# Finer interleaving of the attention side work with projections and FFN, and the early layer norm moved to the scalar engine

A Trainium2 kernel in raw Bass for eight cores, reviewed for correctness before it was run.

## The reference

~~~python
import numpy as np
import jax
import jax.numpy as jnp
def _softmax(x, axis=-1):
    return jax.nn.softmax(x, axis=axis)
def _gelu(x):
    return jax.nn.gelu(x, approximate=True)
def _silu(x):
    return jax.nn.silu(x)
def _sigmoid(x):
    return jax.nn.sigmoid(x)
def _layernorm(x, axis=-1, eps=1e-5):
    m = jnp.mean(x, axis=axis, keepdims=True)
    v = jnp.var(x, axis=axis, keepdims=True)
    return (x - m) / jnp.sqrt(v + eps)
def _scatter_add(tgt, idx, src, axis=0):
    return tgt.at[idx].add(src)
def _segment_sum(src, seg, n):
    return jax.ops.segment_sum(src, seg, n)
kernel_name = 'mk_sandwich_d1_jaxref_1024_491c61'
def setup_inputs(seed: int = 0):
    np.random.seed(seed)
    _w = jnp.asarray
    def _L0_attn_setup():
        import jax, jax.numpy as jnp
        import numpy as np
        HEADS = 8
        K_SIZE = 64
        key = jax.random.key(seed)
        k1, k2, k3, k4 = jax.random.split(key, 4)
        B, C, D = (4, 2048, 1024)
        return {'x': jax.random.normal(k1, (B, C, D), dtype=jnp.float32), 'Mq': jax.random.normal(k2, (D, HEADS * K_SIZE), dtype=jnp.float32) * 0.02, 'Mk': jax.random.normal(k3, (D, HEADS * K_SIZE), dtype=jnp.float32) * 0.02, 'Mv': jax.random.normal(k4, (D, 1024), dtype=jnp.float32) * 0.02}
    _L0_attn_in = _L0_attn_setup()
    def _L0_ffn_setup():
        import jax, jax.numpy as jnp
        import numpy as np
        DIM = 1024
        HIDDEN = 3072
        SCALE = 1.0 / 127.0
        def _dequant(w_int, dtype):
            return w_int.astype(dtype) * jnp.asarray(SCALE, dtype)
        key = jax.random.key(seed)
        k_x, k_g, k_u, k_d = jax.random.split(key, 4)
        x = jax.random.normal(k_x, (4, 2048, DIM), dtype=jnp.float32)
        w_gate = jax.random.randint(k_g, (HIDDEN, DIM), -127, 128, dtype=jnp.int32)
        w_up = jax.random.randint(k_u, (HIDDEN, DIM), -127, 128, dtype=jnp.int32)
        w_down = jax.random.randint(k_d, (DIM, HIDDEN), -127, 128, dtype=jnp.int32)
        return {'x': x, 'w_gate': w_gate, 'w_up': w_up, 'w_down': w_down}
    _L0_ffn_in = _L0_ffn_setup()
    _d = {
        "L0_attn_x": _L0_attn_in["x"],
        "L0_attn_Mq": _L0_attn_in["Mq"],
        "L0_attn_Mk": _L0_attn_in["Mk"],
        "L0_attn_Mv": _L0_attn_in["Mv"],
        "L0_ffn_w_gate": _L0_ffn_in["w_gate"],
        "L0_ffn_w_up": _L0_ffn_in["w_up"],
        "L0_ffn_w_down": _L0_ffn_in["w_down"],
    }
    _x0 = _d["L0_attn_x"]
    _d["L0_attn_x"] = jax.random.normal(jax.random.fold_in(jax.random.key(seed), 1), (16, 2048, 1024), dtype=_x0.dtype)
    del _x0
    return _d
def reference(L0_attn_x, L0_attn_Mq, L0_attn_Mk, L0_attn_Mv, L0_ffn_w_gate, L0_ffn_w_up, L0_ffn_w_down):
    def _L0_attn_ref(x, Mq, Mk, Mv):
        import jax, jax.numpy as jnp
        import numpy as np
        HEADS = 8
        K_SIZE = 64
        B, C, _ = x.shape
        H, K = (HEADS, K_SIZE)
        V = Mv.shape[1] // H
        q = (x @ Mq).reshape(B, H, C, K)
        k = (x @ Mk).reshape(B, H, C, K)
        v = (x @ Mv).reshape(B, H, C, V)
        scores = jnp.einsum('bhqk,bhck->bhqc', q, k).reshape(B * H, C, C)
        att = jax.nn.softmax(scores / jnp.sqrt(jnp.float32(K)), axis=1)
        att4 = att.reshape(B, C, H, C)
        out = jnp.einsum('bqhc,bhcd->bqhd', att4, v)
        return out.reshape(B, C, H * V)
    def _L0_ffn_ref(x, w_gate, w_up, w_down):
        import jax, jax.numpy as jnp
        import numpy as np
        DIM = 1024
        HIDDEN = 3072
        SCALE = 1.0 / 127.0
        def _dequant(w_int, dtype):
            return w_int.astype(dtype) * jnp.asarray(SCALE, dtype)
        wg = _dequant(w_gate, x.dtype)
        wu = _dequant(w_up, x.dtype)
        wd = _dequant(w_down, x.dtype)
        gate = jnp.einsum('bsd,hd->bsh', x, wg)
        up = jnp.einsum('bsd,hd->bsh', x, wu)
        h = jax.nn.silu(gate) * up
        return jnp.einsum('bsh,dh->bsd', h, wd)
    x = L0_attn_x
    x = x + _layernorm(_L0_attn_ref(_layernorm(x, axis=-1), L0_attn_Mq, L0_attn_Mk, L0_attn_Mv), axis=-1)
    x = x + _layernorm(_L0_ffn_ref(_layernorm(x, axis=-1), L0_ffn_w_gate, L0_ffn_w_up, L0_ffn_w_down), axis=-1)
    return x
~~~

## The kernel before

This version passed the check below.

~~~python
import numpy as np
from contextlib import ExitStack
import concourse.bass as bass
import concourse.mybir as mybir
from concourse.bass_utils import run_bass_kernel_spmd
from concourse.alu_op_type import AluOpType
F32 = mybir.dt.float32
BF16 = mybir.dt.bfloat16
I32 = mybir.dt.int32
AF = mybir.ActivationFunctionType
AL = AluOpType
NB = 2
D = 1024
HID = 3072
NHT = 24
EPS = 1e-5
EPS4 = 1e-5 * (254.0 * 127.0 * 127.0) ** 2
NBLK = 8
NKT = 256
LAG = 2
LEAD = 6.0
QUIET = 5
MM = 0.216
class Program:
    ENGINES = ("tensor", "scalar", "vector", "gpsimd", "sync")
    def __init__(self, nc, es):
        self.nc, self.es = nc, es
        self.h, self.count = {}, {}
        self.ops = {e: [] for e in self.ENGINES}
        self.now, self.pending, self.order = 0.0, [], 0
        for e in ("tensor", "scalar", "vector", "gpsimd"):
            self.sem("c_" + e)
    def sem(self, name):
        self.h[name] = self.es.enter_context(self.nc.semaphore(name))
        self.count[name] = 0
        return name
    def put(self, eng, fn, waits, inc=None, amt=1):
        self.ops[eng].append(([w for w in waits if w is not None], fn, inc, amt))
        if inc is None:
            return None
        self.count[inc] += amt
        return (inc, self.count[inc])
    def act(self, fn, *waits):
        return self.put("scalar", fn, waits, "c_scalar")
    def dve(self, fn, *waits):
        return self.put("vector", fn, waits, "c_vector")
    def pool(self, fn, *waits):
        return self.put("gpsimd", fn, waits, "c_gpsimd")
    def mm(self, out, lhsT, rhs, start, stop, waits=(), done=False):
        return self.put(
            "tensor", lambda t: t.matmul(out, lhsT, rhs, start=start, stop=stop),
            waits, "c_tensor" if done else None)
    def dma(self, eng, dst, src, sem, *waits):
        return self.put(eng, lambda e: e.dma_start(dst, src), waits, sem, 16)
    def flip(self, dst, src, sem, *waits):
        return self.put("sync", lambda e: e.dma_start_transpose(dst, src), waits, sem, 16)
    def later(self, delay, fn):
        self.order += 1
        self.pending.append((self.now + delay, self.order, fn))
    def tick(self, cost):
        self.now += cost
        while True:
            due = sorted(p for p in self.pending if p[0] <= self.now)
            if not due:
                return
            self.pending.remove(due[0])
            due[0][2]()
    def drain(self):
        while self.pending:
            self.tick(1.0)
    def flush(self):
        with self.nc.Block("main") as block:
            for name in self.ENGINES:
                def body(eng, ops=self.ops[name]):
                    seen = {}
                    for waits, fn, inc, amt in ops:
                        for s, v in waits:
                            if seen.get(s, 0) < v:
                                seen[s] = v
                                eng.wait_ge(self.h[s], v)
                        if fn is None:
                            continue
                        made = fn(eng)
                        if inc is not None:
                            made.then_inc(self.h[inc], amt)
                getattr(block, name)(body)
def build():
    nc = bass.Bass("TRN2", target_bir_lowering=False, dynamic_dma_scratch_size=16384)
    x_hbm = nc.dram_tensor("x", [NB, 2048, D], F32, kind="ExternalInput").ap()
    mq_hbm = nc.dram_tensor("mq", [D, 512], F32, kind="ExternalInput").ap()
    mk_hbm = nc.dram_tensor("mk", [D, 512], F32, kind="ExternalInput").ap()
    mv_hbm = nc.dram_tensor("mv", [D, D], F32, kind="ExternalInput").ap()
    gu_hbm = nc.dram_tensor("gu", [NHT, 128, 2048], I32, kind="ExternalInput").ap()
    wd_hbm = nc.dram_tensor("wd", [NHT, 128, 1024], I32, kind="ExternalInput").ap()
    out_hbm = nc.dram_tensor("out", [NB, 2048, D], F32, kind="ExternalOutput").ap()
    gu_bf = nc.dram_tensor("gu_bf", [NHT, 128, 2048], BF16, kind="Internal").ap()
    qk_d = nc.dram_tensor("qk_d", [16, 128, 3072], BF16, kind="Internal").ap()
    v_d = nc.dram_tensor("v_d", [NB * 16, 128, 1024], BF16, kind="Internal").ap()
    es = ExitStack()
    P = Program(nc, es)
    def sb(name, shape, dt, scope=es):
        return scope.enter_context(nc.sbuf_tensor(name, shape, dt))
    def pt(name, shape, dt):
        return es.enter_context(nc.psum_tensor(name, shape, dt))
    q_xl = [P.sem(f"q_xl{i}") for i in range(4)]
    q_xnT = [P.sem(f"q_xnT{i}") for i in range(8)]
    q_w = [P.sem(f"q_w{i}") for i in range(3)]
    q_qks = [P.sem(f"q_qks{i}") for i in range(NBLK)]
    q_vs = [P.sem(f"q_vs{i}") for i in range(4)]
    q_qk = [P.sem(f"q_qk{i}") for i in range(2)]
    q_v = [P.sem(f"q_v{i}") for i in range(6)]
    q_x1 = [P.sem(f"q_x1{i}") for i in range(8)]
    q_x2T = [P.sem(f"q_x2T{i}") for i in range(8)]
    q_conv = [P.sem(f"q_conv{i}") for i in range(12)]
    q_wgu = [P.sem(f"q_wgu{i}") for i in range(4)]
    q_wd = P.sem("q_wd")
    q_out = [P.sem(f"q_out{i}") for i in range(8)]
    mhalf = sb("mhalf", [128, 2], F32)
    ident = sb("ident", [128, 128], BF16)
    io_p = sb("io_p", [128, 128], F32)
    io_c = sb("io_c", [128, 128], F32)
    bnA = sb("bnA", [128, 48], F32)
    mvA = sb("mvA", [128, 8], F32)
    vfA = sb("vfA", [128, 4], F32)
    rsA = sb("rsA", [128, 4], F32)
    bnB = sb("bnB", [128, 96], F32)
    mvB = sb("mvB", [128, 16], F32)
    vfB = sb("vfB", [128, 8], F32)
    rsB = sb("rsB", [128, 8], F32)
    nbB = sb("nbB", [128, 8], F32)
    bnC = sb("bnC", [128, 24], F32)
    mvC = sb("mvC", [128, 4], F32)
    vfC = sb("vfC", [128, 2], F32)
    rsC = sb("rsC", [128, 2], F32)
    nbC = sb("nbC", [128, 2], F32)
    accx = sb("accx", [128, 16], F32)
    ssum = sb("ssum", [128, 8], F32)
    rsx = sb("rsx", [128, 8], F32)
    E = [sb(f"E{i}", [128, 2048], BF16) for i in range(4)]
    vt = [sb(f"vt{i}", [128, 1024], BF16) for i in range(6)]
    qk = [sb(f"qk{i}", [128, 3072], BF16) for i in range(2)]
    x1 = [sb(f"x1_{i}", [128, 1024], F32) for i in range(8)]
    y2 = [sb(f"y2_{i}", [128, 1024], F32) for i in range(2)]
    x2 = [sb(f"x2_{i}", [128, 1024], BF16) for i in range(2)]
    x2T = [sb(f"x2T{i}", [128, 8 * 512], BF16) for i in range(2)]
    ramp = ExitStack()
    xl = [sb(f"xl{i}", [128, 1024], F32, ramp) for i in range(4)]
    xn = [sb(f"xn{i}", [128, 1024], BF16, ramp) for i in range(3)]
    wq = sb("wq", [128, 8 * 512], BF16, ramp)
    wk = sb("wk", [128, 8 * 512], BF16, ramp)
    wv = sb("wv", [128, 8 * 1024], BF16, ramp)
    xnT = [sb(f"xnT{i}", [128, 8 * 512], BF16, ramp) for i in range(2)]
    vst = [sb(f"vst{i}", [128, 2048], BF16, ramp) for i in range(4)]
    qst = [sb(f"qst{i}", [128, 2048], BF16, ramp) for i in range(2)]
    kst = [sb(f"kst{i}", [128, 2048], BF16, ramp) for i in range(2)]
    ramp.close()
    wgu = [sb(f"wgu{i}", [128, 2048], BF16) for i in range(4)]
    th = [sb(f"th{i}", [128, 512], F32) for i in range(2)]
    hT = sb("hT", [128, NHT * 512], BF16)
    wd = sb("wd_sb", [128, NHT * 1024], BF16)
    y4 = [sb(f"y4_{i}", [128, 1024], F32) for i in range(2)]
    Op = [pt(f"Op{i}", [128, 1024], F32) for i in range(2)]
    early = ExitStack()
    tp = [early.enter_context(nc.psum_tensor(f"tp{i}", [128, 1024], BF16)) for i in range(2)]
    early.close()
    Sp = pt("Sp", [128, 1024], F32)
    F = [pt(f"F{i}", [128, 512], F32) for i in range(2)]
    const_done = P.dve(lambda v: v.memset(mhalf[:, :], -0.5))
    P.pool(lambda g: g.iota(io_p[:, :], pattern=[[0, 128]], base=0, channel_multiplier=1,
                            allow_small_or_imprecise_dtypes=True))
    io_done = P.pool(lambda g: g.iota(io_c[:, :], pattern=[[1, 128]], base=0, channel_multiplier=0,
                                      allow_small_or_imprecise_dtypes=True))
    ident_done = P.dve(lambda v: v.tensor_tensor(ident[:, :], io_p[:, :], io_c[:, :], AL.is_equal), io_done)
    def ln_stats(src, bn, mv, vf, rs, s, eps, *waits):
        P.dve(lambda v: v.bn_stats(bn[:, 12 * s:12 * s + 6], src[:, 0:512]), *waits)
        t = P.dve(lambda v: v.bn_stats(bn[:, 12 * s + 6:12 * s + 12], src[:, 512:1024]))
        t = P.dve(lambda v: v.bn_aggr(mv[:, 2 * s:2 * s + 2], bn[:, 12 * s:12 * s + 12]), t)
        t = P.dve(lambda v: v.tensor_scalar(
            vf[:, s:s + 1], mv[:, 2 * s + 1:2 * s + 2], eps, None, AL.add), t)
        return P.pool(lambda g: g.tensor_tensor(
            rs[:, s:s + 1], vf[:, s:s + 1], mhalf[:, 0:1], AL.pow), t, const_done)
    def ln_apply(dst, src, mv, rs, s, *waits):
        return P.dve(lambda v: v.tensor_scalar(
            dst[:, :], src[:, :], mv[:, 2 * s:2 * s + 1], rs[:, s:s + 1],
            AL.subtract, AL.mult), *waits)
    def ln_shift(mv, rs, nb, s, ready):
        return P.pool(lambda g: g.tensor_scalar(
            nb[:, s:s + 1], mv[:, 2 * s:2 * s + 1], rs[:, s:s + 1], -1.0, AL.mult, AL.mult), ready)
    def ln_scale(y, rs, nb, s, *waits):
        return P.act(lambda a: a.activation(y[:, :], y[:, :], AF.Identity, bias=nb[:, s:s + 1],
                                            scale=rs[:, s:s + 1]), *waits)
    def add_tile(xt, y, *waits):
        return P.dve(lambda v: v.tensor_tensor(xt[:, :], xt[:, :], y[:, :], AL.add), *waits)
    xl_tok, xl_free, xn_read, xnT_tok, tp_free, proj_done = {}, {}, {}, {}, {}, {}
    def load_x(T, *waits):
        xl_tok[T] = P.dma("sync", xl[T % 4][:, :],
                          x_hbm[T // 16, 128 * (T % 16):128 * (T % 16 + 1), :],
                          q_xl[T % 4], *waits)
    def ln1(T):
        s, blk, j = T % 4, T // 4, T % 4
        ready = ln_stats(xl[s], bnA, mvA, vfA, rsA, s, EPS, xl_tok[T])
        dst = bass.AP(xnT[blk % 2], 128 * j, [[4096, 128], [512, 8], [1, 128]])
        over = proj_done[blk - 2] if blk >= 2 else None
        def finish():
            t = xl_free[T] = ln_apply(xn[T % 3], xl[s], mvA, rsA, s, ready, xn_read.get(T - 3))
            if blk >= 5:
                xn_read[T] = xnT_tok[T] = P.flip(dst, xn[T % 3][:, :], q_xnT[4 * (blk % 2) + j], t, over)
            else:
                P.later(1.0, lambda: turn(t))
            if T + 4 < 32:
                load_x(T + 4, t)
        def turn(t):
            bank = tp[T % 2]
            for dt in range(8):
                first = [t, tp_free.get(T - 2), ident_done] if dt == 0 else ()
                done = P.put("tensor", lambda e, dt=dt: e.transpose(
                    bank[:, 128 * dt:128 * (dt + 1)], xn[T % 3][:, 128 * dt:128 * (dt + 1)],
                    ident[:, :]), first, "c_tensor" if dt == 7 else None)
            xn_read[T] = done
            xnT_tok[T] = tp_free[T] = P.act(lambda a: a.copy(dst, bank[:, :]), done, over)
        P.later(1.0, finish)
    evac_n = [0]
    def evac(dst, bank, done, *waits):
        evac_n[0] += 1
        if evac_n[0] % 2:
            return P.dve(lambda v: v.tensor_copy(dst, bank), done, *waits)
        return P.act(lambda a: a.copy(dst, bank), done, *waits)
    bank_free = {}
    qk_stored, v_stored = {}, {}
    def proj_units(blk, banks):
        par = blk % 2
        xT = xnT[par]
        qk_ev, v_ev = {}, {}
        turn = [0]
        def bank():
            turn[0] += 1
            return banks[turn[0] % len(banks)]
        def group(lhs, rhs, ready):
            name, ap = bank()
            done = None
            for dt in range(8):
                first = [bank_free.get(name), *ready] if dt == 0 else ()
                done = P.mm(ap, lhs(dt), rhs(dt), dt == 0, dt == 7, first, done=dt == 7)
            return name, ap, done
        def qk_unit(which, i):
            w, st = (wq, qst[par]) if which == 0 else (wk, kst[par])
            ready = [w_tok[which], *(xnT_tok[4 * blk + j] for j in range(4))]
            name, ap, done = group(lambda dt: w[:, 512 * dt + 128 * i:512 * dt + 128 * (i + 1)],
                                   lambda dt: xT[:, 512 * dt:512 * (dt + 1)], ready)
            dst = bass.AP(st, 256 * i, [[2048, 128], [1024, 2], [1, 256]])
            prev = [qk_stored[blk - 2]] if blk >= 2 else []
            qk_ev[i] = bank_free[name] = evac(dst, ap, done, *prev)
            if i == 3:
                ev = [qk_ev[n] for n in range(4)]
                row = 2 * blk * 128 * 3072
                if which == 0:
                    P.dma("sync", bass.AP(qk_d.tensor, row, [[3072, 128], [128 * 3072, 2], [1, 1024]]),
                          bass.AP(st, 0, [[2048, 128], [1024, 2], [1, 1024]]), q_qks[blk], *ev)
                    return
                P.dma("sync", bass.AP(qk_d.tensor, row + 1024,
                                      [[3072, 128], [128 * 3072, 2], [1, 1024]]),
                      bass.AP(st, 0, [[2048, 128], [1024, 2], [1, 1024]]), q_qks[blk], *ev)
                for half in range(2):
                    qk_stored[blk] = P.dma(
                        "sync", bass.AP(qk_d.tensor, row + 2048 + 64 * half * 3072,
                                        [[3072, 64], [128 * 3072, 2], [1, 1024]]),
                        bass.AP(st, 64 * (1 - half) * 2048, [[2048, 64], [1024, 2], [1, 1024]]),
                        q_qks[blk], *ev)
        def v_unit(j, c2):
            ready = [w_tok[2], xnT_tok[4 * blk + j]]
            name, ap, done = group(lambda dt: xT[:, 512 * dt + 128 * j:512 * dt + 128 * (j + 1)],
                                   lambda dt: wv[:, 1024 * dt + 512 * c2:1024 * dt + 512 * (c2 + 1)],
                                   ready)
            if j == 3 and c2 == 1:
                proj_done[blk] = done
            half, hh = j % 2, j // 2
            st = vst[2 * par + half]
            dst = bass.AP(st, 1024 * c2 + 128 * hh, [[2048, 128], [256, 4], [1, 128]])
            v_ev[j, c2] = bank_free[name] = evac(dst, ap, done, v_stored.get((blk - 2, half)))
            if hh == 1 and c2 == 1:
                b, k4 = blk // 4, blk % 4
                v_stored[blk, half] = P.dma(
                    "sync", bass.AP(v_d.tensor, (16 * b + half) * 131072 + 256 * k4,
                                    [[1024, 128], [2 * 131072, 8], [1, 256]]),
                    bass.AP(st, 0, [[2048, 128], [256, 8], [1, 256]]), q_vs[2 * par + half],
                    *(v_ev[half + 2 * a, c] for a in range(2) for c in range(2)))
        units = [lambda w=w, i=i: qk_unit(w, i) for w in range(2) for i in range(4)]
        units += [lambda j=j, c=c: v_unit(j, c) for j in range(4) for c in range(2)]
        return units
    qk_tok, v_tok, exp_tok, vs_tok, av_tok = {}, {}, {}, {}, {}
    s_done, op_free, x1_tok, x1_out = {}, {}, {}, {}
    x2T_tok = {}
    def load_qk(G):
        qk_tok[G] = P.dma("sync", qk[G % 2][:, :], qk_d[G, :, :], q_qk[G % 2],
                          qk_stored[G // 2], s_done.get(16 * (G - 2) + 15))
    def load_v(K):
        b, t = K // 128, K % 16
        stored = [v_stored[4 * b + 2 + p, h] for p in range(2) for h in range(2)]
        v_tok[K] = P.dma("sync", vt[K % 6][:, :], v_d[16 * b + t, :, :], q_v[K % 6],
                         *stored, av_tok.get(K - 6))
    def load_x1(n):
        x1_tok[n] = P.dma("sync", x1[n % 8][:, :],
                          x_hbm[n // 16, 128 * (n % 16):128 * (n % 16 + 1), :], q_x1[n % 8],
                          x1_out.get(n - 8))
    def s_unit(K, c):
        G, t = K // 16, K % 16
        if c == 0 and t == 0 and G + 1 < 16:
            load_qk(G + 1)
        buf = qk[G % 2]
        m, half = t // 2, t % 2
        own, other = (1024, 2048) if m % 2 == 0 else (2048, 1024)
        col = 256 * (m // 2) + 128 * half
        free = exp_tok.get((K, 0)) if c else exp_tok.get((K - 1, 1))
        P.mm(Sp[:, 0:512], buf[0:64, own + col:own + col + 128],
             buf[0:64, 512 * c:512 * (c + 1)], True, True, [free, qk_tok[G]] + s_first)
        s_first.clear()
        done = P.mm(Sp[:, 512:1024], buf[64:128, other + col:other + col + 128],
                    buf[64:128, 512 * c:512 * (c + 1)], True, True, done=True)
        if c:
            s_done[K] = done
        e, a = E[K % 4], 2 * (K % 8) + c
        exp_tok[K, c] = P.act(
            lambda s: s.activation(e[:, 1024 * c:1024 * (c + 1)], Sp[:, :], AF.Exp, scale=0.125,
                                   accum_out=accx[:, a:a + 1]), done, av_tok.get(K - 4))
        if c:
            P.later(1.5, lambda: v_scale(K))
    def v_scale(K):
        s, v_ = K % 8, vt[K % 6]
        t = P.dve(lambda v: v.tensor_tensor(ssum[:, s:s + 1], accx[:, 2 * s:2 * s + 1],
                                            accx[:, 2 * s + 1:2 * s + 2], AL.add), exp_tok[K, 1])
        t = P.dve(lambda v: v.reciprocal(rsx[:, s:s + 1], ssum[:, s:s + 1]), t)
        vs_tok[K] = P.dve(lambda v: v.tensor_scalar(v_[:, :], v_[:, :], rsx[:, s:s + 1], None,
                                                    AL.mult), t, v_tok[K])
    def av_unit(K, part):
        G, t = K // 16, K % 16
        e, v_ = E[K % 4], vt[K % 6]
        for h in range(4 * part, 4 * part + 4):
            i, odd = h // 2, h % 2
            col = 1024 * (i // 2) + 512 * odd + 256 * (i % 2)
            for d in range(2):
                waits = []
                if h % 4 == 0 and d == 0:
                    waits = [vs_tok[K]] + (op_free.get((G - 1, part), []) if t == 0 else [])
                end = h % 4 == 3 and d == 1
                tok = P.mm(Op[d][:, 128 * h:128 * (h + 1)], e[:, col + 128 * d:col + 128 * (d + 1)],
                           v_[:, 128 * h:128 * (h + 1)], t == 0 and h % 4 == 0,
                           t == 15 and h % 4 == 3, waits, done=end)
        if t == 15:
            unload(G, part, tok)
        if part == 1:
            av_tok[K] = tok
            if K + 6 < NKT:
                load_v(K + 6)
            if t == 15:
                ln2(G)
    def unload(G, c, done):
        lo, hi = 512 * c, 512 * (c + 1)
        busy = ln2_done.get(G - 1, [None, None])
        t0 = P.act(lambda a: a.copy(y2[0][:, lo:hi], Op[0][:, lo:hi]), done, busy[0])
        t1 = P.dve(lambda v: v.tensor_copy(y2[1][:, lo:hi], Op[1][:, lo:hi]), done, busy[1])
        op_free[G, c] = [t0, t1]
    def ln2(G):
        blk, a = G // 2, 2 * (G % 2)
        ready, shift, x1_done = {}, {}, {}
        def stats():
            for d in range(2):
                s = a + d
                load_x1(2 * G + d)
                ready[d] = ln_stats(y2[d], bnB, mvB, vfB, rsB, s, EPS, op_free[G, 0][d], op_free[G, 1][d])
                shift[d] = ln_shift(mvB, rsB, nbB, s, ready[d])
        def scale(d):
            t = ln_scale(y2[d], rsB, nbB, a + d, shift[d])
            P.later(1.2, lambda: residual(d, t))
        def residual(d, t):
            n = 2 * G + d
            x1_done[d] = add_tile(x1[n % 8], y2[d], t, x1_tok[n])
            if d:
                ln2_done[G] = [x1_done[0], x1_done[1]]
                P.later(0.5, stats3)
        def stats3():
            for d in range(2):
                ready[d] = ln_stats(x1[(2 * G + d) % 8], bnB, mvB, vfB, rsB, 4 + a + d, EPS, x1_done[d])
            P.later(3.0, flip)
        def flip():
            for d in range(2):
                n, jj = 2 * G + d, 2 * (G % 2) + d
                t = ln_apply(x2[d], x1[n % 8], mvB, rsB, 4 + a + d, ready[d], x2T_tok.get(n - 2))
                dst = bass.AP(x2T[blk % 2], 128 * jj, [[4096, 128], [512, 8], [1, 128]])
                x2T_tok[n] = P.flip(dst, x2[d][:, :], q_x2T[4 * (blk % 2) + jj], t, up_done.get(blk - 2))
        P.later(1.5, stats)
        P.later(5.0, lambda: scale(0))
        P.later(7.0, lambda: scale(1))
    ln2_done, up_done = {}, {}
    wgu_tok, wgu_read, th_read, gu_free, ln4_done = {}, {}, {}, {}, {}
    def load_wgu(i):
        ht = i % NHT
        wgu_tok[i] = P.dma("sync", wgu[i % 4][:, :], gu_bf[ht, :, :], q_wgu[i % 4],
                           conv_tok[ht // 2], wgu_read.get(i - 4), *(xl_idle if i < 4 else ()))
    def gate_unit(n, ht):
        i = NHT * n + ht
        w, xT = wgu[i % 4], x2T[n % 2]
        for dt in range(8):
            first = [wgu_tok[i], bank_free.get("F0"),
                     *(x2T_tok[4 * n + j] for j in range(4))] if dt == 0 else ()
            done = P.mm(F[0][:, :], w[:, 128 * dt:128 * (dt + 1)], xT[:, 512 * dt:512 * (dt + 1)],
                        dt == 0, dt == 7, first, done=dt == 7)
        t_ = th[i % 2]
        tanh = P.act(lambda s: s.activation(t_[:, :], F[0][:, :], AF.Tanh, scale=1.0 / 254.0),
                     done, th_read.get(i - 2), *(th_idle if i < 2 else ()))
        def finish():
            bank_free["F0"] = gated[i] = P.dve(lambda v: v.scalar_tensor_tensor(
                t_[:, :], t_[:, :], 1.0, F[0][:, :], AL.add, AL.mult), tanh)
        P.later(0.7, finish)
    gated = {}
    def up_unit(n, ht):
        i = NHT * n + ht
        w, xT, t_ = wgu[i % 4], x2T[n % 2], th[i % 2]
        for dt in range(8):
            first = [bank_free.get("F1")] if dt == 0 else ()
            done = P.mm(F[1][:, :], w[:, 1024 + 128 * dt:1024 + 128 * (dt + 1)],
                        xT[:, 512 * dt:512 * (dt + 1)], dt == 0, dt == 7, first, done=dt == 7)
        wgu_read[i] = done
        if ht == NHT - 1:
            up_done[n] = done
        if i + 4 < NHT * NBLK:
            load_wgu(i + 4)
        dst = hT[:, 512 * ht:512 * (ht + 1)]
        bank_free["F1"] = th_read[i] = h_done[i] = P.dve(
            lambda v: v.tensor_tensor(dst, t_[:, :], F[1][:, :], AL.mult), done, gated[i],
            *(hT_idle if i < NHT else ()))
    h_done = {}
    def down_unit(n, j, part):
        half = part // 2
        for ht in range(12 * (part % 2), 12 * (part % 2) + 12):
            first = []
            if ht == 0:
                first = [bank_free[f"F{half}"], h_done[NHT * n + NHT - 2], *wd_tok]
            elif ht == NHT - 1:
                first = [h_done[NHT * n + NHT - 1]]
            tok = P.mm(F[half][:, :], hT[:, 512 * ht + 128 * j:512 * ht + 128 * (j + 1)],
                       wd[:, 1024 * ht + 512 * half:1024 * ht + 512 * (half + 1)],
                       ht == 0, ht == NHT - 1, first, done=ht == NHT - 1)
        if part % 2:
            half_out(n, j, half, tok)
    def half_out(n, j, half, done):
        m = 4 * n + j
        y, s = y4[m % 2], m % 2
        busy, lo = ln4_done.get(m - 2), 512 * half
        if half == 0:
            t = P.act(lambda a: a.copy(y[:, 0:512], F[0][:, :]), done, busy)
        else:
            t = P.dve(lambda v: v.tensor_copy(y[:, 512:1024], F[1][:, :]), done, busy)
        bank_free[f"F{half}"] = t
        def stats():
            o = 12 * s + 6 * half
            b = P.dve(lambda v: v.bn_stats(bnC[:, o:o + 6], y[:, lo:lo + 512]), t)
            if half:
                b = P.dve(lambda v: v.bn_aggr(mvC[:, 2 * s:2 * s + 2], bnC[:, 12 * s:12 * s + 12]), b)
                b = P.dve(lambda v: v.tensor_scalar(
                    vfC[:, s:s + 1], mvC[:, 2 * s + 1:2 * s + 2], EPS4, None, AL.add), b)
                b = P.pool(lambda g: g.tensor_tensor(
                    rsC[:, s:s + 1], vfC[:, s:s + 1], mhalf[:, 0:1], AL.pow), b, const_done)
                b = ln_shift(mvC, rsC, nbC, s, b)
                P.later(2.5, lambda: scale(b))
        def scale(ready):
            t = ln_scale(y, rsC, nbC, s, ready)
            P.later(1.2, lambda: residual(t))
        def residual(t):
            ln4_done[m] = add_tile(x1[m % 8], y, t)
            P.later(1.0, store)
        def store():
            x1_out[m] = P.dma("sync", out_hbm[m // 16, 128 * (m % 16):128 * (m % 16 + 1), :],
                              x1[m % 8][:, :], q_out[m % 8], ln4_done[m])
        P.later(0.8, stats)
    side = [lambda K=K, c=c: (0.25, s_unit(K, c)) for K in range(LAG) for c in range(2)]
    for K in range(NKT):
        for part in range(2):
            if K + LAG < NKT:
                side.append(lambda K=K, c=part: (0.25, s_unit(K + LAG, c)))
            side.append(lambda K=K, c=part: (0.52, av_unit(K, c)))
    side_at = [0]
    def run_side(upto):
        while side_at[0] < min(upto, len(side)):
            cost, _ = side[side_at[0]]()
            side_at[0] += 1
            P.tick(cost)
    w_tok, conv_tok, wd_tok, s_first = {}, {}, [], []
    for T in range(4):
        load_x(T)
    for which, (w, src, cols) in enumerate(((wq, mq_hbm, 512), (wk, mk_hbm, 512), (wv, mv_hbm, 1024))):
        w_tok[which] = P.dma("gpsimd", bass.AP(w, 0, [[8 * cols, 128], [cols, 8], [1, cols]]),
                             bass.AP(src.tensor, 0, [[cols, 128], [128 * cols, 8], [1, cols]]),
                             q_w[which], xl_tok[0])
    for T in range(4):
        ln1(T)
        P.tick(1.1)
    P.tick(1.0)
    def convert(c, *waits):
        conv_tok[c] = P.dma("gpsimd", gu_bf[2 * c:2 * c + 2, :, :], gu_hbm[2 * c:2 * c + 2, :, :],
                            q_conv[c], *waits)
    wide = [(f"O{i}", Op[i // 2][:, 512 * (i % 2):512 * (i % 2 + 1)]) for i in range(4)]
    narrow = [(f"F{i}", F[i][:, :]) for i in range(2)]
    u0, u1 = proj_units(0, wide), proj_units(1, wide)
    first = u0[0:4] + u1[0:4] + u0[4:8] + u1[4:8] + u0[8:16] + u1[8:16]
    rest = [u for blk in (2, 3) for u in proj_units(blk, wide)]
    early_ln = {0: 4, 1: 5, 2: 6, 24: 8, 25: 9, 26: 10, 27: 11,
                32: 12, 34: 13, 36: 14, 38: 15, 48: 16, 50: 17, 52: 18, 54: 19}
    early_conv = {22: 0, 28: 1, 36: 2, 44: 3, 52: 4}
    for u, unit in enumerate(first + rest):
        if u in early_ln:
            ln1(early_ln[u])
        if u == 2:
            ln1(7)
        unit()
        if u in early_conv:
            convert(early_conv[u], ("c_tensor", P.count["c_tensor"]))
        P.tick(8 * MM)
    for c in range(2):
        op_free[-1, c] = [bank_free[f"O{c}"], bank_free[f"O{2 + c}"]]
    s_first += [tp_free[18], tp_free[19]]
    load_qk(0)
    for K in range(6):
        load_v(K)
    for blk in range(4, 8):
        for u, unit in enumerate(proj_units(blk, narrow)):
            if u % 3 == 0 and u < 12 and blk < 7:
                ln1(4 * (blk + 1) + u // 3)
            unit()
            if u == 8:
                convert(blk + 1, ("c_tensor", P.count["c_tensor"]))
            if blk == 7 and u == 4:
                xl_idle = [xl_free[T] for T in range(28, 32)]
                for i in range(4):
                    load_wgu(i)
            P.tick(8 * MM)
            at = 16 * (blk - 4) + u + 1 - QUIET
            if at > 0:
                run_side(int(4 * (32 + LEAD) * at / (64 - QUIET)))
    th_idle = [xn_read[29], xn_read[30], xn_read[31]]
    hT_idle = [proj_done[7]]
    ramp_idle = [proj_done[7], qk_stored[6], qk_stored[7], *(v_stored[b, h] for b in (6, 7) for h in range(2))]
    for c in range(9, 12):
        convert(c, proj_done[7])
    for c in range(12):
        src = bass.AP(wd_hbm.tensor, 2 * c * 131072, [[1024, 128], [131072, 2], [1, 1024]])
        dst = bass.AP(wd, 2 * c * 1024, [[NHT * 1024, 128], [1024, 2], [1, 1024]])
        t = P.dma("gpsimd", dst, src, q_wd, *ramp_idle)
    wd_tok.append(t)
    UNITS = 2 * NHT + 16
    for n in range(NBLK):
        u = 0
        def beside(cost):
            P.tick(cost)
            f = n + u / UNITS
            run_side(int(4 * (32 * (1 + f) + LEAD)))
        for ht in range(NHT):
            for unit in (gate_unit, up_unit):
                unit(n, ht)
                u += 1
                beside(8 * MM)
        for j in range(4):
            for part in range(4):
                down_unit(n, j, part)
                u += 1
                beside(12 * MM)
    P.drain()
    for i in range(8):
        P.put("sync", None, [(q_out[i], P.count[q_out[i]])])
    P.flush()
    es.close()
    return nc
_CACHE = {}
def kernel(L0_attn_x, L0_attn_Mq, L0_attn_Mk, L0_attn_Mv,
           L0_ffn_w_gate, L0_ffn_w_up, L0_ffn_w_down):
    x = np.ascontiguousarray(np.asarray(L0_attn_x, dtype=np.float32))
    mq = np.ascontiguousarray(np.asarray(L0_attn_Mq, dtype=np.float32))
    mk = np.ascontiguousarray(np.asarray(L0_attn_Mk, dtype=np.float32))
    mv = np.ascontiguousarray(np.asarray(L0_attn_Mv, dtype=np.float32))
    wg = np.asarray(L0_ffn_w_gate, dtype=np.int32).reshape(NHT, 128, 8, 128)
    wu = np.asarray(L0_ffn_w_up, dtype=np.int32).reshape(NHT, 128, 8, 128)
    gu = np.ascontiguousarray(np.stack([wg, wu], axis=1).transpose(0, 4, 1, 3, 2)).reshape(NHT, 128, 2048)
    wd = np.asarray(L0_ffn_w_down, dtype=np.int32).reshape(D, NHT, 128)
    wd = np.ascontiguousarray(wd.transpose(1, 2, 0))
    if "nc" not in _CACHE:
        _CACHE["nc"] = build()
    nc = _CACHE["nc"]
    in_maps = []
    for c in range(8):
        in_maps.append({
            "x": x[NB * c:NB * (c + 1)],
            "mq": mq, "mk": mk, "mv": mv, "gu": gu, "wd": wd,
        })
    res = run_bass_kernel_spmd(nc, in_maps, core_ids=list(range(8)))
    return np.concatenate([r["out"] for r in res.results], axis=0)
~~~

## The change

The change spreads the attention score and value units more evenly among the projection and FFN matmuls. It hands control to the side queue half-way through each accumulation group, and `SPACE` keeps score units apart. For the first five blocks the layer-norm application moves from the vector engine to the scalar engine, using a precomputed shift `nbA` and an Identity activation. The `x1` loads, weight conversions and `wd` loads are reissued at points where the DMA queues have room, and the ramp delays are retuned to the new costs.

~~~diff
--- before.py
+++ after.py
@@ -20,15 +20,17 @@
 LAG = 2
 LEAD = 6.0
 QUIET = 5
 MM = 0.216
+SPACE = 1.6
 class Program:
     ENGINES = ("tensor", "scalar", "vector", "gpsimd", "sync")
     def __init__(self, nc, es):
         self.nc, self.es = nc, es
         self.h, self.count = {}, {}
         self.ops = {e: [] for e in self.ENGINES}
         self.now, self.pending, self.order = 0.0, [], 0
+        self.beside = lambda share: None
         for e in ("tensor", "scalar", "vector", "gpsimd"):
             self.sem("c_" + e)
     def sem(self, name):
         self.h[name] = self.es.enter_context(self.nc.semaphore(name))
@@ -64,8 +66,11 @@
             if not due:
                 return
             self.pending.remove(due[0])
             due[0][2]()
+    def spent(self, cost, share):
+        self.tick(cost)
+        self.beside(share)
     def drain(self):
         while self.pending:
             self.tick(1.0)
     def flush(self):
@@ -122,8 +127,9 @@
     bnA = sb("bnA", [128, 48], F32)
     mvA = sb("mvA", [128, 8], F32)
     vfA = sb("vfA", [128, 4], F32)
     rsA = sb("rsA", [128, 4], F32)
+    nbA = sb("nbA", [128, 4], F32)
     bnB = sb("bnB", [128, 96], F32)
     mvB = sb("mvB", [128, 16], F32)
     vfB = sb("vfB", [128, 8], F32)
     rsB = sb("rsB", [128, 8], F32)
@@ -185,10 +191,10 @@
             AL.subtract, AL.mult), *waits)
     def ln_shift(mv, rs, nb, s, ready):
         return P.pool(lambda g: g.tensor_scalar(
             nb[:, s:s + 1], mv[:, 2 * s:2 * s + 1], rs[:, s:s + 1], -1.0, AL.mult, AL.mult), ready)
-    def ln_scale(y, rs, nb, s, *waits):
-        return P.act(lambda a: a.activation(y[:, :], y[:, :], AF.Identity, bias=nb[:, s:s + 1],
+    def ln_scale(dst, y, rs, nb, s, *waits):
+        return P.act(lambda a: a.activation(dst[:, :], y[:, :], AF.Identity, bias=nb[:, s:s + 1],
                                             scale=rs[:, s:s + 1]), *waits)
     def add_tile(xt, y, *waits):
         return P.dve(lambda v: v.tensor_tensor(xt[:, :], xt[:, :], y[:, :], AL.add), *waits)
     xl_tok, xl_free, xn_read, xnT_tok, tp_free, proj_done = {}, {}, {}, {}, {}, {}
@@ -200,16 +206,20 @@
         s, blk, j = T % 4, T // 4, T % 4
         ready = ln_stats(xl[s], bnA, mvA, vfA, rsA, s, EPS, xl_tok[T])
         dst = bass.AP(xnT[blk % 2], 128 * j, [[4096, 128], [512, 8], [1, 128]])
         over = proj_done[blk - 2] if blk >= 2 else None
+        if blk < 5:
+            ready = ln_shift(mvA, rsA, nbA, s, ready)
         def finish():
-            t = xl_free[T] = ln_apply(xn[T % 3], xl[s], mvA, rsA, s, ready, xn_read.get(T - 3))
-            if blk >= 5:
+            if blk < 5:
+                t = ln_scale(xn[T % 3], xl[s], rsA, nbA, s, ready, xn_read.get(T - 3))
+                P.later(1.2, lambda: turn(t))
+            else:
+                t = ln_apply(xn[T % 3], xl[s], mvA, rsA, s, ready, xn_read[T - 3])
                 xn_read[T] = xnT_tok[T] = P.flip(dst, xn[T % 3][:, :], q_xnT[4 * (blk % 2) + j], t, over)
-            else:
-                P.later(1.0, lambda: turn(t))
+            xl_free[T] = t
             if T + 4 < 32:
-                load_x(T + 4, t)
+                load_x(T + 4, t, w_tok[0])
         def turn(t):
             bank = tp[T % 2]
             for dt in range(8):
                 first = [t, tp_free.get(T - 2), ident_done] if dt == 0 else ()
@@ -217,9 +227,9 @@
                     bank[:, 128 * dt:128 * (dt + 1)], xn[T % 3][:, 128 * dt:128 * (dt + 1)],
                     ident[:, :]), first, "c_tensor" if dt == 7 else None)
             xn_read[T] = done
             xnT_tok[T] = tp_free[T] = P.act(lambda a: a.copy(dst, bank[:, :]), done, over)
-        P.later(1.0, finish)
+        P.later(2.2, finish)
     evac_n = [0]
     def evac(dst, bank, done, *waits):
         evac_n[0] += 1
         if evac_n[0] % 2:
@@ -240,8 +250,10 @@
             done = None
             for dt in range(8):
                 first = [bank_free.get(name), *ready] if dt == 0 else ()
                 done = P.mm(ap, lhs(dt), rhs(dt), dt == 0, dt == 7, first, done=dt == 7)
+                if dt == 3:
+                    P.spent(4 * MM, 0.5)
             return name, ap, done
         def qk_unit(which, i):
             w, st = (wq, qst[par]) if which == 0 else (wk, kst[par])
             ready = [w_tok[which], *(xnT_tok[4 * blk + j] for j in range(4))]
@@ -288,9 +300,9 @@
         units += [lambda j=j, c=c: v_unit(j, c) for j in range(4) for c in range(2)]
         return units
     qk_tok, v_tok, exp_tok, vs_tok, av_tok = {}, {}, {}, {}, {}
     s_done, op_free, x1_tok, x1_out = {}, {}, {}, {}
-    x2T_tok = {}
+    x2T_tok, s_at = {}, [0.0]
     def load_qk(G):
         qk_tok[G] = P.dma("sync", qk[G % 2][:, :], qk_d[G, :, :], q_qk[G % 2],
                           qk_stored[G // 2], s_done.get(16 * (G - 2) + 15))
     def load_v(K):
@@ -300,11 +312,12 @@
                          *stored, av_tok.get(K - 6))
     def load_x1(n):
         x1_tok[n] = P.dma("sync", x1[n % 8][:, :],
                           x_hbm[n // 16, 128 * (n % 16):128 * (n % 16 + 1), :], q_x1[n % 8],
-                          x1_out.get(n - 8))
+                          x1_out[n - 8] if n >= 8 else None)
     def s_unit(K, c):
         G, t = K // 16, K % 16
+        s_at[0] = P.now
         if c == 0 and t == 0 and G + 1 < 16:
             load_qk(G + 1)
         buf = qk[G % 2]
         m, half = t // 2, t % 2
@@ -344,8 +357,11 @@
                 end = h % 4 == 3 and d == 1
                 tok = P.mm(Op[d][:, 128 * h:128 * (h + 1)], e[:, col + 128 * d:col + 128 * (d + 1)],
                            v_[:, 128 * h:128 * (h + 1)], t == 0 and h % 4 == 0,
                            t == 15 and h % 4 == 3, waits, done=end)
+        if t == 11 and part == 0:
+            load_x1(2 * G)
+            load_x1(2 * G + 1)
         if t == 15:
             unload(G, part, tok)
         if part == 1:
             av_tok[K] = tok
@@ -364,13 +380,12 @@
         ready, shift, x1_done = {}, {}, {}
         def stats():
             for d in range(2):
                 s = a + d
-                load_x1(2 * G + d)
                 ready[d] = ln_stats(y2[d], bnB, mvB, vfB, rsB, s, EPS, op_free[G, 0][d], op_free[G, 1][d])
                 shift[d] = ln_shift(mvB, rsB, nbB, s, ready[d])
         def scale(d):
-            t = ln_scale(y2[d], rsB, nbB, a + d, shift[d])
+            t = ln_scale(y2[d], y2[d], rsB, nbB, a + d, shift[d])
             P.later(1.2, lambda: residual(d, t))
         def residual(d, t):
             n = 2 * G + d
             x1_done[d] = add_tile(x1[n % 8], y2[d], t, x1_tok[n])
@@ -403,8 +418,10 @@
             first = [wgu_tok[i], bank_free.get("F0"),
                      *(x2T_tok[4 * n + j] for j in range(4))] if dt == 0 else ()
             done = P.mm(F[0][:, :], w[:, 128 * dt:128 * (dt + 1)], xT[:, 512 * dt:512 * (dt + 1)],
                         dt == 0, dt == 7, first, done=dt == 7)
+            if dt == 3:
+                P.spent(4 * MM, 0.5)
         t_ = th[i % 2]
         tanh = P.act(lambda s: s.activation(t_[:, :], F[0][:, :], AF.Tanh, scale=1.0 / 254.0),
                      done, th_read.get(i - 2), *(th_idle if i < 2 else ()))
         def finish():
@@ -418,8 +435,10 @@
         for dt in range(8):
             first = [bank_free.get("F1")] if dt == 0 else ()
             done = P.mm(F[1][:, :], w[:, 1024 + 128 * dt:1024 + 128 * (dt + 1)],
                         xT[:, 512 * dt:512 * (dt + 1)], dt == 0, dt == 7, first, done=dt == 7)
+            if dt == 3:
+                P.spent(4 * MM, 0.5)
         wgu_read[i] = done
         if ht == NHT - 1:
             up_done[n] = done
         if i + 4 < NHT * NBLK:
@@ -439,8 +458,10 @@
                 first = [h_done[NHT * n + NHT - 1]]
             tok = P.mm(F[half][:, :], hT[:, 512 * ht + 128 * j:512 * ht + 128 * (j + 1)],
                        wd[:, 1024 * ht + 512 * half:1024 * ht + 512 * (half + 1)],
                        ht == 0, ht == NHT - 1, first, done=ht == NHT - 1)
+            if ht % 12 == 5:
+                P.spent(6 * MM, 0.5)
         if part % 2:
             half_out(n, j, half, tok)
     def half_out(n, j, half, done):
         m = 4 * n + j
@@ -462,29 +483,32 @@
                     rsC[:, s:s + 1], vfC[:, s:s + 1], mhalf[:, 0:1], AL.pow), b, const_done)
                 b = ln_shift(mvC, rsC, nbC, s, b)
                 P.later(2.5, lambda: scale(b))
         def scale(ready):
-            t = ln_scale(y, rsC, nbC, s, ready)
+            t = ln_scale(y, y, rsC, nbC, s, ready)
             P.later(1.2, lambda: residual(t))
         def residual(t):
             ln4_done[m] = add_tile(x1[m % 8], y, t)
             P.later(1.0, store)
         def store():
             x1_out[m] = P.dma("sync", out_hbm[m // 16, 128 * (m % 16):128 * (m % 16 + 1), :],
                               x1[m % 8][:, :], q_out[m % 8], ln4_done[m])
         P.later(0.8, stats)
-    side = [lambda K=K, c=c: (0.25, s_unit(K, c)) for K in range(LAG) for c in range(2)]
+    side = [("s", K, c) for K in range(LAG) for c in range(2)]
     for K in range(NKT):
-        for part in range(2):
+        for c in range(2):
             if K + LAG < NKT:
-                side.append(lambda K=K, c=part: (0.25, s_unit(K + LAG, c)))
-            side.append(lambda K=K, c=part: (0.52, av_unit(K, c)))
+                side.append(("s", K + LAG, c))
+            side.append(("av", K, c))
     side_at = [0]
     def run_side(upto):
         while side_at[0] < min(upto, len(side)):
-            cost, _ = side[side_at[0]]()
+            kind, K, c = side[side_at[0]]
+            if kind == "s" and P.now - s_at[0] < SPACE and upto - side_at[0] < 6:
+                return
+            (s_unit if kind == "s" else av_unit)(K, c)
             side_at[0] += 1
-            P.tick(cost)
+            P.tick(0.42 if kind == "s" else 0.45)
     w_tok, conv_tok, wd_tok, s_first = {}, {}, [], []
     for T in range(4):
         load_x(T)
     for which, (w, src, cols) in enumerate(((wq, mq_hbm, 512), (wk, mk_hbm, 512), (wv, mv_hbm, 1024))):
@@ -492,78 +516,84 @@
                              bass.AP(src.tensor, 0, [[cols, 128], [128 * cols, 8], [1, cols]]),
                              q_w[which], xl_tok[0])
     for T in range(4):
         ln1(T)
-        P.tick(1.1)
-    P.tick(1.0)
+        P.tick(1.75)
+    for _ in range(8):
+        P.tick(0.5)
     def convert(c, *waits):
         conv_tok[c] = P.dma("gpsimd", gu_bf[2 * c:2 * c + 2, :, :], gu_hbm[2 * c:2 * c + 2, :, :],
                             q_conv[c], *waits)
     wide = [(f"O{i}", Op[i // 2][:, 512 * (i % 2):512 * (i % 2 + 1)]) for i in range(4)]
     narrow = [(f"F{i}", F[i][:, :]) for i in range(2)]
     u0, u1 = proj_units(0, wide), proj_units(1, wide)
     first = u0[0:4] + u1[0:4] + u0[4:8] + u1[4:8] + u0[8:16] + u1[8:16]
     rest = [u for blk in (2, 3) for u in proj_units(blk, wide)]
-    early_ln = {0: 4, 1: 5, 2: 6, 24: 8, 25: 9, 26: 10, 27: 11,
+    early_ln = {24: 8, 25: 9, 26: 10, 27: 11,
                 32: 12, 34: 13, 36: 14, 38: 15, 48: 16, 50: 17, 52: 18, 54: 19}
     early_conv = {22: 0, 28: 1, 36: 2, 44: 3, 52: 4}
+    later_conv = {(4, 4): 5, (5, 0): 6, (5, 12): 7, (6, 8): 8}
     for u, unit in enumerate(first + rest):
         if u in early_ln:
             ln1(early_ln[u])
-        if u == 2:
-            ln1(7)
+        if u == 0:
+            for T in range(4, 8):
+                ln1(T)
         unit()
         if u in early_conv:
             convert(early_conv[u], ("c_tensor", P.count["c_tensor"]))
-        P.tick(8 * MM)
+        P.tick(4 * MM)
     for c in range(2):
         op_free[-1, c] = [bank_free[f"O{c}"], bank_free[f"O{2 + c}"]]
     s_first += [tp_free[18], tp_free[19]]
     load_qk(0)
     for K in range(6):
         load_v(K)
+    main = [0.0]
+    def beside_proj(share):
+        main[0] += share
+        if main[0] > QUIET:
+            run_side(int(4 * (32 + LEAD) * (main[0] - QUIET) / (64 - QUIET)))
+    P.beside = beside_proj
     for blk in range(4, 8):
         for u, unit in enumerate(proj_units(blk, narrow)):
             if u % 3 == 0 and u < 12 and blk < 7:
                 ln1(4 * (blk + 1) + u // 3)
             unit()
-            if u == 8:
-                convert(blk + 1, ("c_tensor", P.count["c_tensor"]))
+            if (blk, u) in later_conv:
+                convert(later_conv[blk, u], ("c_tensor", P.count["c_tensor"]))
             if blk == 7 and u == 4:
                 xl_idle = [xl_free[T] for T in range(28, 32)]
                 for i in range(4):
                     load_wgu(i)
-            P.tick(8 * MM)
-            at = 16 * (blk - 4) + u + 1 - QUIET
-            if at > 0:
-                run_side(int(4 * (32 + LEAD) * at / (64 - QUIET)))
+            P.spent(4 * MM, 0.5)
     th_idle = [xn_read[29], xn_read[30], xn_read[31]]
     hT_idle = [proj_done[7]]
     ramp_idle = [proj_done[7], qk_stored[6], qk_stored[7], *(v_stored[b, h] for b in (6, 7) for h in range(2))]
-    for c in range(9, 12):
-        convert(c, proj_done[7])
-    for c in range(12):
+    def load_wd(c, *waits):
         src = bass.AP(wd_hbm.tensor, 2 * c * 131072, [[1024, 128], [131072, 2], [1, 1024]])
         dst = bass.AP(wd, 2 * c * 1024, [[NHT * 1024, 128], [1024, 2], [1, 1024]])
-        t = P.dma("gpsimd", dst, src, q_wd, *ramp_idle)
-    wd_tok.append(t)
+        wd_tok[:] = [P.dma("gpsimd", dst, src, q_wd, *ramp_idle, *waits)]
+    first_block = {1: lambda *w: convert(9, *w), 4: lambda *w: convert(10, *w), 7: lambda *w: convert(11, *w)}
+    for c in range(12):
+        first_block[9 + c] = lambda *w, c=c: load_wd(c, *w)
     UNITS = 2 * NHT + 16
+    main = [0.0]
+    def beside_ffn(share):
+        main[0] += share
+        run_side(int(4 * (32 * (1 + main[0] / UNITS) + LEAD)))
+    P.beside = beside_ffn
     for n in range(NBLK):
-        u = 0
-        def beside(cost):
-            P.tick(cost)
-            f = n + u / UNITS
-            run_side(int(4 * (32 * (1 + f) + LEAD)))
         for ht in range(NHT):
             for unit in (gate_unit, up_unit):
                 unit(n, ht)
-                u += 1
-                beside(8 * MM)
+                P.spent(4 * MM, 0.5)
+            if n == 0 and ht in first_block:
+                first_block[ht](("c_tensor", P.count["c_tensor"]))
         for j in range(4):
             for part in range(4):
                 down_unit(n, j, part)
-                u += 1
-                beside(12 * MM)
+                P.spent(6 * MM, 0.5)
     P.drain()
     for i in range(8):
         P.put("sync", None, [(q_out[i], P.count[q_out[i]])])
     P.flush()
~~~

## The check

The check is the build for the chip, then a run in the instruction-level simulator with its race detector on. The run must end, and the outputs must be finite and agree with the reference within bounds. The ways it can end:

A. it passes
B. a data race: two accesses to the same memory (SBUF, PSUM or DRAM) that nothing orders, a PSUM bank conflict among them
C. a semaphore race: a wait that different increments can meet, or an increment or clear that is not ordered with a wait and can change what the wait sees
D. deadlock or hang: instructions wait on each other for ever, whether the build finds the cycle, the simulator stops, or the run times out
E. NaN or inf turns up in an output or on the way
F. wrong values: finite, but they differ from the reference by more than the check allows
G. a read of memory that was never written or still holds another tile's data, or an access out of bounds
H. the build refuses the kernel: no space, an operand or instruction that the hardware rules do not allow, or a check of the builder such as low-precision accumulation
I. the chip stops the program with an error

## The review, before the run

**Deadlock.** Every wait names a token that an earlier `put` returned, and each engine runs in trace order. The wait graph therefore follows trace order and has no cycle. A dependency can be lost where a token is looked up with `.get` before it exists, so those lookups carry the risk.

**`xn`, three buffers, T = 4..7 (least trust).** `finish` writes `xn[T % 3]` on ACT with `xn_read.get(T - 3)` as its only guard against an older reader. For `blk < 5`, `xn_read[T]` is set in `turn(T)`. `finish` schedules that with `P.later(1.2, lambda: turn(t))`.

- The ramp reaches now = 4·1.75 + 8·0.5 = 11.0 with tiles 0..3 turned.
- At `u == 0`, `for T in range(4, 8): ln1(T)` runs with no tick between calls, so all four `finish` closures are due at 13.2.
- Trace time then goes 11.864, 12.728, 13.592, and one `tick` runs finish 4, 5, 6 and 7 in a row.
- `turn(4)` is due at 14.792 and runs at 15.32, inside unit 2.
- `finish(7)` therefore sees `xn_read.get(4)` as None. It writes `xn[7 % 3] = xn[1]`, the buffer that tile 4 still occupies.

Nothing else orders the two accesses. `ln_scale` for tile 7 waits on Pool's shift, which leads back to DVE statistics, the load of x tile 7, and ACT's tile 3. None of these follows the PE transposes of tile 4. Those transposes wait for tile 4's ACT token, `tp_free[2]` and `ident_done`, not for tile 7's write.

ACT has scales 4, 5, 6 and 7 back to back. PE reaches transpose 4 only after two and a half projection units. The write and the read of `xn[1]` are unordered, and tile 4 would probably be transposed from tile 7's data. The old schedule called `ln1` at u = 0, 1, 2, 2 with shorter delays, so `turn(4)` was traced before `finish(7)`.

**Other `xn` trips.** Tiles 8..11 start one unit (1.728) apart and 12..19 at least two units apart. `turn(T-3)` is traced before `finish(T)` there. For `blk >= 5` the direct `xn_read[T - 3]` exists.

**`xl`, `mvA`, `rsA`, `nbA`.** `load_x(T + 4, t, w_tok[0])` waits for the read of `xl`, ACT's for `blk < 5` and DVE's after that. That read follows Pool, which follows the DVE statistics. The next statistics wait for that load, so slot reuse is ordered. `w_tok[0]` is set before any `finish` runs.

**PSUM.** Mid-group `P.spent` inserts transposes into `tp`, or scores into `Sp` and value products into `Op`, while a group is open in another bank. In the early phase the open group is in `Op` and the inserts go to `tp`. Later it is in F0 or F1. The has_written clearing described in the Trainium skill's "PSUM — Partial Sum Buffer" page works per bank, so these groups do not disturb each other. `s_first` still guards `Sp` over `tp`.

**Keys at build.**
- `xnT_tok[4..7]` exist by u = 4.
- `proj_done[0]` exists at u = 23, before `ln1(8)`.
- `x1_out[0]` and `x1_out[1]` exist when value unit K = 75 is traced, in FFN block 1.
- `gated[i]` is set 0.7 after the gate, within the following 0.864 tick.
- conv 9, 10 and 11 are queued before the `load_wgu` calls that need them.

**Side queue.** `SPACE` can hold back fewer than six entries, about 1.5 K of the 6 K lead. The roughly 12 µs second-norm chain still finishes before `gate_unit` needs `x2T_tok`.

**Semaphores.** `q_wd` is waited at its full count of 192. `q_xl` has one load in flight per slot.

**Space and numerics.** `nbA` adds 16 bytes per partition. The main buffers take about 202 KiB of 208, so it fits. Scale plus shift equals subtract then multiply up to fp32 rounding.

Chances: A 6%, B 85%, C 1%, D 1%, E 1%, F 4%, G 1%, H 1%, I 0%.

Forecast: B.

## The result

The version failed with a data race.

~~~text
RaceCondition: Single-core race (core 0)
WRITE(xn1) without proper synchronization with prior op READ(xn1) which is PE instruction #53, but this WRITE is only synchronized with PE instructions through #32.
Prior Instruction I-106 :  PE Matmult out=[dt.bfloat16@tp0_set:[[1024, 128], [1, 128]]] in=[dt.bfloat16@ident_set:[[128, 128], [1, 128]], dt.bfloat16@xn1_set:[[1024, 128], [1, 128]]] start_tensor_calc=True stop_tensor_calc=True is_transpose=True tile_size=(128, 128) tile_position=(0, 0) 
Current Instruction I-12382 : ACT Activation out=[dt.bfloat16@xn1_set:[[1024, 128], [1, 1024]]] in=[dt.float32@xl3_set:[[1024, 128], [1, 1024]], dt.float32@nbA_set+3:[[4, 128], [1, 1]], dt.float32@rsA_set+3:[[4, 128], [1, 1]], 0] func=ActivationFunctionType.Identity  update:S[c_scalar]++1
~~~

## The repair

A later version passed the same check. Against the failing version:

~~~diff
--- before.py
+++ after.py
@@ -151,7 +151,7 @@
     x2T = [sb(f"x2T{i}", [128, 8 * 512], BF16) for i in range(2)]
     ramp = ExitStack()
     xl = [sb(f"xl{i}", [128, 1024], F32, ramp) for i in range(4)]
-    xn = [sb(f"xn{i}", [128, 1024], BF16, ramp) for i in range(3)]
+    xn = [sb(f"xn{i}", [128, 1024], BF16, ramp) for i in range(4)]
     wq = sb("wq", [128, 8 * 512], BF16, ramp)
     wk = sb("wk", [128, 8 * 512], BF16, ramp)
     wv = sb("wv", [128, 8 * 1024], BF16, ramp)
@@ -211,11 +211,11 @@
             ready = ln_shift(mvA, rsA, nbA, s, ready)
         def finish():
             if blk < 5:
-                t = ln_scale(xn[T % 3], xl[s], rsA, nbA, s, ready, xn_read.get(T - 3))
+                t = ln_scale(xn[T % 4], xl[s], rsA, nbA, s, ready, xn_read[T - 4] if T >= 4 else None)
                 P.later(1.2, lambda: turn(t))
             else:
-                t = ln_apply(xn[T % 3], xl[s], mvA, rsA, s, ready, xn_read[T - 3])
-                xn_read[T] = xnT_tok[T] = P.flip(dst, xn[T % 3][:, :], q_xnT[4 * (blk % 2) + j], t, over)
+                t = ln_apply(xn[T % 4], xl[s], mvA, rsA, s, ready, xn_read[T - 4])
+                xn_read[T] = xnT_tok[T] = P.flip(dst, xn[T % 4][:, :], q_xnT[4 * (blk % 2) + j], t, over)
             xl_free[T] = t
             if T + 4 < 32:
                 load_x(T + 4, t, w_tok[0])
@@ -224,7 +224,7 @@
             for dt in range(8):
                 first = [t, tp_free.get(T - 2), ident_done] if dt == 0 else ()
                 done = P.put("tensor", lambda e, dt=dt: e.transpose(
-                    bank[:, 128 * dt:128 * (dt + 1)], xn[T % 3][:, 128 * dt:128 * (dt + 1)],
+                    bank[:, 128 * dt:128 * (dt + 1)], xn[T % 4][:, 128 * dt:128 * (dt + 1)],
                     ident[:, :]), first, "c_tensor" if dt == 7 else None)
             xn_read[T] = done
             xnT_tok[T] = tp_free[T] = P.act(lambda a: a.copy(dst, bank[:, :]), done, over)
@@ -566,7 +566,7 @@
                 for i in range(4):
                     load_wgu(i)
             P.spent(4 * MM, 0.5)
-    th_idle = [xn_read[29], xn_read[30], xn_read[31]]
+    th_idle = [xn_read[T] for T in range(28, 32)]
     hT_idle = [proj_done[7]]
     ramp_idle = [proj_done[7], qk_stored[6], qk_stored[7], *(v_stored[b, h] for b in (6, 7) for h in range(2))]
     def load_wd(c, *waits):
~~~

## Which parts matter

Each of these was run through the same check:

- the repair without its part at lines 569 to 569 (from `th_idle = [xn_read[29], xn_read[30], xn_read[31]]`) of the failing version: passed the check
- only the part of the repair at lines 214 to 218 (from `t = ln_scale(xn[T % 3], xl[s], rsA, nbA, s, ready, xn_read.get(T - 3))`) of the failing version: was refused by the build ("IndexError: list index out of range /   line 615, in kernel: _CACHE["nc"] = build() /   line 522, in build: P.tick(0.5)")
- only the part of the repair at lines 227 to 227 (from `bank[:, 128 * dt:128 * (dt + 1)], xn[T % 3][:, 128 * dt:128 * (dt + 1)`) of the failing version: was refused by the build ("IndexError: list index out of range /   line 599, in build: P.flush() /   line 91, in flush: getattr(block, name)(body)")
- the repair without its part at lines 154 to 154 (from `xn = [sb(f"xn{i}", [128, 1024], BF16, ramp) for i in range(3)]`) of the failing version: was refused by the build ("IndexError: list index out of range /   line 615, in kernel: _CACHE["nc"] = build() /   line 522, in build: P.tick(0.5)")
- the repair without its part at lines 214 to 218 (from `t = ln_scale(xn[T % 3], xl[s], rsA, nbA, s, ready, xn_read.get(T - 3))`) of the failing version: produced NaN or inf ("NonfiniteError: tp1 has 131072 nan elements, 100%")
- only the part of the repair at lines 154 to 154 (from `xn = [sb(f"xn{i}", [128, 1024], BF16, ramp) for i in range(3)]`) of the failing version: failed with a data race, as before

## Why

**The fault.** Tile 7's layer-norm write into `xn[1]` carries no wait for the PE transposes that read tile 4 from the same buffer. The guard is `xn_read.get(T - 3)`. For `blk < 5`, `xn_read[T]` is set only in `turn(T)`, which `finish` schedules with `P.later(1.2, lambda: turn(t))`. A lookup made before that returns None. `put` drops it without a word: `self.ops[eng].append(([w for w in waits if w is not None], fn, inc, amt))`.

**The trace clock.**
- The ramp ends at 4·1.75 + 8·0.5 = 11.0. `turn(0)` to `turn(3)` have run by 9.0.
- At `u == 0` the loop `for T in range(4, 8):` calls `ln1` four times with no tick between, so all four `finish` closures are due at 13.2.
- The clock then reads 11.864, 12.728 and 13.592. The tick to 13.592, in the middle of unit 1 (units counted from 0), runs all four.
- Tiles 4, 5 and 6 find the tokens of tiles 1, 2 and 3. Tile 7 asks for tile 4's token and gets None.
- `turn(4)` is due at 14.792 and runs at 15.32, in the middle of unit 2.

**The tool's message.** The write uses `xl3`, `nbA_set+3` and `xn1`, so T % 4 = 3 and T % 3 = 1. In the ACT branch that means tile 7 or tile 19. "PE instructions through #32" picks tile 7, because 4 tiles × 8 transposes = 32. ACT had learned of tile 3's transposes and nothing later. Two units of 8 matmuls and half of the third make 32 + 8 + 8 + 4 = 52. Tile 4's first transpose is therefore #53, reading `xn1` into `tp0`, exactly as reported.

The earlier version called `ln1` at u = 0, 1, 2 and 2, with delays of 1.0 and 1.728 per unit. There `turn(4)` was traced before `finish(7)`.

**The repair.** Three parts belong together: four buffers, `T % 4` in the writers, and `T % 4` in the transposes. The writer part also takes its token as `xn_read[T - 4] if T >= 4 else None`. Tiles 4 to 7 now follow tiles 0 to 3 in their buffers, and those tokens exist well before 13.592. Each of these writes is then ordered after the previous reader, so this cures the fault. The strict index would also turn a missing token into a build error (not run).

**The partial runs.**
- The fourth buffer alone left the race, since `T % 3` never selects it.
- The writer part alone, and the repair without the buffer line, both stopped at `P.tick(0.5)`. `finish(3)` is due at 7.45 and indexes `xn[3]` in the first such tick.
- The transpose part alone failed at `P.flush()`, where its lambda is evaluated.
- The repair without the writer part made tile 3 be transposed from `xn[3]`, which nothing had written, so `tp1` was all NaN.

**Unrelated.** The `th_idle` line does not bear on this race; the repair passes without it. By declaration order `th` appears to lie over `xn[0]` and `xn[1]`. With four buffers their last readers are tiles 28 and 29, so the new list matches the layout. The old list omits tile 28. However, the first tanh waits on gate matmuls, and PE had by then waited on `xnT_tok[28]`, which is the same token.

**Not settled.** The message calls the read the prior operation. No output values are shown, so whether tile 4 was actually damaged in this run is unknown. The new version with three buffers and a different spacing of the `ln1` calls was not run; the version before it had three buffers, its own spacing and passed.

## On a chip

Yes, it could do harm. No semaphore holds ACT's tile 7 write behind PE's reads of tile 4, so if ACT gets there first, part or all of tile 4 is transposed from tile 7's data and that tile's projections are wrong. This rests on the code and on the Trainium skill's "Trainium Architecture — The Big Picture", which says that the engines run independently and that unsynchronised access to shared memory is a real hazard; how the timing would fall on a chip is not shown.

## The review in hindsight

The review named the buffer, both tiles, both engines and the letter. The deciding step was to treat a `.get` lookup as a wait that exists only if the token was already recorded at trace time, and then to run the trace clock with numbers: "finish(7)` therefore sees `xn_read.get(4)` as None." Its placement of `turn(4)` "inside unit 2" agrees with PE instruction #53 in the report.

It also closed the indirect paths. It followed tile 7's write back through Pool, DVE and the load to ACT's tile 3. The #32 in the report comes from ACT's own earlier instructions, which waited on tile 3's transposes.

One remark went beyond the evidence: "tile 4 would probably be transposed from tile 7's data". The projection units ahead of the transposes and the loads of tiles 4 to 7 all wait on `w_tok[0]`, so code order alone does not tell which access comes first. The tool lists the read as the earlier one. The forecast did not depend on this.

## What to carry to other kernels

When a generator records completion tokens while it traces, a lookup with a default of None is a wait that disappears if the consumer is traced before the producer. After any change to delays or call order, replay the trace clock for each reused buffer and confirm that the previous reader's token exists when the next writer asks for it. Batching k producers ahead of their readers needs enough buffers for the batch, and each write must still be ordered after its buffer's reader in the earlier batch, by that reader's token or by waits that already follow that reader. Adding a buffer alone left the race, and leaving out the writers' part gave NaN, so check that every index into the ring and the reader token it asks for change with it.
